# A change to a kernel

A Trainium2 kernel in raw Bass. Each change is traced through the code before it is run; then its result is given, and at the end why.

## The inputs

From the reference program:

~~~python
kernel_name = 'mk_xattn_ffn_d2_seqx_r4_43a457'
~~~

The reference program's inputs, by name, type and shape:

~~~text
x: float32 [16, 256, 256]
ctx_1024: float32 [16, 256, 256]
L0_xattn_igate_w: float32 [8, 768]
L0_xattn_igate_b: float32 [8]
L0_xattn_fgate_w: float32 [8, 768]
L0_xattn_fgate_b: float32 [8]
L0_xattn_ln_scale: float32 [256]
L0_ffn_gate_w: float32 [16, 256]
L0_ffn_Wg: float32 [16, 512, 256]
L0_ffn_Wu: float32 [16, 512, 256]
L0_ffn_Wd: float32 [16, 256, 512]
L0_ffn_Ws_g: float32 [512, 256]
L0_ffn_Ws_u: float32 [512, 256]
L0_ffn_Ws_d: float32 [256, 512]
L1_ffn_Wg: float32 [256, 8]
L1_ffn_bg: float32 [8]
L1_ffn_W1: float32 [8, 256, 1024]
L1_ffn_b1: float32 [8, 1024]
L1_ffn_W2: float32 [8, 1024, 256]
L1_ffn_b2: float32 [8, 256]
L1_ffn_gamma: float32 [256]
L1_ffn_beta: float32 [256]
~~~

## The kernel

This version passes the check below. Parts that the changes do not touch are left out, as marked.

~~~python
import numpy as np
import concourse.bass as bass
from concourse import mybir
from contextlib import ExitStack
FP = mybir.dt.float32
BF = mybir.dt.bfloat16
U32 = mybir.dt.uint32
I32 = mybir.dt.int32
FR = mybir.dt.float32r
ALU = mybir.AluOpType
ACT = mybir.ActivationFunctionType
AX = mybir.AxisListType
B, S, D, NH = 16, 256, 256, 8
N = B * S
E0, F0, CAP = 16, 512, 32
E1, H1 = 8, 1024
NT = N // 128
TS = 256
TILES = (2 * N + E1 * (TS - 1)) // TS
EPS = 1e-5
ROW = D + 2
REG = N + TS
# ... lines 23 to 25 left out
    def __init__(self, eng, sem=None, val=0):
        self.eng, self.sem, self.val, self.marked, self.t = eng, sem, val, False, 0.0
def flat(x):
    if x is None:
        return
    if isinstance(x, Handle):
        yield x
    else:
        for y in x:
            yield from flat(y)
class Program:
    def __init__(self, nc, ctx):
        self.nc, self.ctx = nc, ctx
        self.q = {e: [] for e in ("tensor", "vector", "scalar", "gpsimd", "sync")}
        self.sems = {e: ctx.enter_context(nc.semaphore(f"s_{e}")) for e in self.q}
        self.lanes = {}
        self.time = {e: 0.0 for e in self.q}
    def op(self, eng, fn, *after, cost=100):
        h = Handle(eng)
        ws = list(flat(after))
        self.time[eng] = h.t = max([self.time[eng]] + [w.t + (130 if w.eng == eng else 200) for w in ws]) + cost
        for w in ws:
            w.marked = True
        self.q[eng].append((fn, ws, h))
        return h
    def lane(self, name, n):
        if name not in self.lanes:
            self.lanes[name] = [[self.ctx.enter_context(self.nc.semaphore(f"d_{name}{i}")), 0, None]
                                for i in range(n)] + [0]
        return self.lanes[name]
# ... lines 56 to 70 left out
    def barrier(self):
        hs = []
        for e in self.q:
            own = [h for _, _, h in self.q[e] if h is not None and h.sem is None]
            hs += own[-1:]
        for l in self.lanes.values():
            hs += [x[2] for x in l[:-1] if x[2]]
        for h in hs:
            h.marked = True
        for e in self.q:
            self.q[e].append((None, hs, None))
# ... lines 82 to 109 left out
    def __init__(self, t):
        self.t, self._free, self.busy = t, [], False
    @property
    def free(self):
        return self._free
    @free.setter
    def free(self, x):
        self._free, self.busy = list(flat(x)), False
    def take(self):
        assert not self.busy, "the buffer's last users aren't queued yet"
        self.busy = True
        return self
class Ring:
    def __init__(self, slots):
        self.slots, self.i = slots, -1
    def next(self):
        self.i = (self.i + 1) % len(self.slots)
        return self.slots[self.i].take()
    def get(self):
        me = Blocked()
        while True:
            free = [x for x in self.slots if not x.busy]
            if free:
                return min(free, key=lambda x: max([h.t for h in x.free], default=0)).take()
            yield me
class Blocked:
    __slots__ = ()
def until(cond):
    me = Blocked()
    while not cond():
        yield me
def interleave(gens):
    ready = [(0.0, n, g) for n, g in enumerate(gens)]
    blocked = []
    now = 0.0
    while ready or blocked:
        assert ready, "all generators are blocked"
        ready.sort(key=lambda x: x[:2])
        t, n, g = ready.pop(0)
        now = max(now, t)
        todo = [(n, g, None)]
        moved = False
        while todo:
            n, g, last = todo.pop(0)
            try:
                got = next(g)
            except StopIteration:
                moved = True
            else:
                if isinstance(got, Blocked):
                    moved = moved or got is not last
                    blocked.append((n, g, got))
                else:
                    ready.append((max([h.t for h in flat(got)], default=now), n, g))
                    moved = True
            if moved and not todo and blocked:
                todo, blocked, moved = sorted(blocked, key=lambda x: x[0]), [], False
def pipeline(makers):
    run = []
    for make in list(makers) + [None] * 99:
        if make:
            run.append(make())
        run = [g for g in run if next(g, run) is not run]
def zip_(*gens):
    live = list(gens)
    while live:
        live = [g for g in live if next(g, live) is not live]
        if live:
            yield
class Tables:
    def __init__(self):
        self.queue, self.kind, self.n = [], None, 0
    def get(self, kind):
        me = Blocked()
        self.queue.append(me)
        while self.queue[0] is not me or (self.n and self.kind != kind):
            yield me
        self.queue.pop(0)
        self.kind = kind
        self.n += 1
    def put(self):
        self.n -= 1
def build(nc, A, out, stop=99):
    ctx = ExitStack()
    with ctx:
        P = Program(nc, ctx)
        def sem(name):
            return ctx.enter_context(nc.semaphore(name))
        def dram(name, shape, dt=FP):
            return nc.dram_tensor(name, shape, dt, kind="Internal").ap()
# ... lines 200 to 204 left out
        banks = [Slot(ctx.enter_context(nc.psum_tensor(f"pb{i}", [128, 512], FP))) for i in range(8)]
        class Mem:
            made = 0
            def __init__(self):
                self.st = ExitStack()
            def sb(self, name, shape, dt=FP):
                Mem.made += 1
                return self.st.enter_context(nc.sbuf_tensor(f"{name}_{Mem.made}", shape, dt))
            def ring(self, name, n, shape, dt=FP):
                return Ring([Slot(self.sb(f"{name}{i}", shape, dt)) for i in range(n)])
        G = Mem()
        ctx.enter_context(G.st)
        pe = lambda fn, *a, cost=100: P.op("tensor", fn, *a, cost=cost)
        dve = lambda fn, *a, n=8: P.op("vector", fn, *a, cost=60 + 1.04 * n)
        act = lambda fn, *a, n=128: P.op("scalar", fn, *a, cost=190 + 0.83 * n)
        pool = lambda fn, *a, n=150: P.op("gpsimd", fn, *a, cost=100 + 3.4 * n)
        def load(out_, in_, *a, n=8):
            return P.dma("sync", "ld", n, lambda e: e.dma_start(out_, in_), *a)
        def store(out_, in_, *a, n=4):
            return P.dma("sync", "st", n, lambda e: e.dma_start(out_, in_), *a)
        def mm(o, l, r, s, t, *a):
            return pe(lambda e: e.matmul(o, l, r, start=s, stop=t), *a,
                      cost=max(64, r.free_size()) * (4 if r.dtype == FP else 1) / 2.4)
        def tr(o, i, idn, *a):
            return pe(lambda e: e.transpose(o, i, idn), *a, cost=210)
        ident = G.sb("ident", [128, 128])
        ones = G.sb("ones", [128, 256])
        hm8 = G.sb("hm8", [128, 8])
        hm4 = G.sb("hm4", [128, 4])
        tri = G.sb("tri", [128, 128])
        stri = G.sb("stri", [128, 128])
        idxJ = G.sb("idxJ", [128, 4, E0], U32)
        wJ = G.sb("wJ", [128, 4, E0])
        c_id0 = pool(lambda e: e.memset(ident[:, :], 0.0))
        c_ones = pool(lambda e: e.memset(ones[:, :], 1.0))
        c_id = pool(lambda e: e.affine_select(out=ident[:, :], in_=ident[:, :], compare_op=ALU.not_equal, fill=1.0,
                                              base=0, pattern=[[-1, 128]], channel_multiplier=1), c_id0)
        c = None
        for j in range(4):
            c = dve(lambda e, j=j: e.tensor_copy(hm8[32 * j:32 * j + 32, :], ident[0:32, 0:8]), c_id)
        c_h8 = c
        c_a = pool(lambda e: e.affine_select(out=hm4[:, :], in_=ones[:, 0:4], compare_op=ALU.is_ge, fill=0.0,
                                             base=0, pattern=[[-32, 4]], channel_multiplier=1), c_ones)
        c_h4 = pool(lambda e: e.affine_select(out=hm4[:, :], in_=hm4[:, :], compare_op=ALU.is_ge, fill=0.0,
                                              base=31, pattern=[[32, 4]], channel_multiplier=-1), c_a)
        c_tri = pool(lambda e: e.affine_select(out=tri[:, :], in_=ones[:, 0:128], compare_op=ALU.is_ge, fill=0.0,
                                               base=0, pattern=[[1, 128]], channel_multiplier=-1), c_ones)
        c_stri = pool(lambda e: e.affine_select(out=stri[:, :], in_=ones[:, 0:128], compare_op=ALU.is_gt, fill=0.0,
                                                base=0, pattern=[[1, 128]], channel_multiplier=-1), c_ones)
        mhalf = G.sb("mhalf", [128, 1])
        c_mh = pool(lambda e: e.memset(mhalf[:, :], -0.5))
        identb = G.sb("identb", [128, 128], BF)
        maskb = G.sb("maskb", [128, 128], BF)
        c_mk = [dve(lambda e: e.tensor_copy(identb[:, :], ident[:, :]), c_id),
                dve(lambda e: e.tensor_scalar(maskb[:, :], tri[:, :], 1.0, 1e30, ALU.subtract, ALU.mult), c_tri)]
        consts = [c_id, c_ones, c_h8, c_h4, c_tri, c_stri]
        M1 = Mem()
        gw0 = M1.sb("gw0", [128, 2, 6, 8])
# ... lines 263 to 278 left out
        hmb = M1.sb("hmb", [128, 8], BF)
        z1 = pool(lambda e: e.memset(gw[:, :, :, :, :], 0.0))
        z2 = pool(lambda e: e.memset(gb[:, :, :, :], 0.0))
        ld = []
        for t, w in enumerate((A["igate_w"], A["fgate_w"])):
# ... lines 284 to 292 left out
        c_ob = dve(lambda e: e.tensor_copy(onesb[:, :], ones[:, 0:128]), c_ones)
        h = pool(lambda e: e.iota(pint[:, 0:1], [[0, 1]], base=0, channel_multiplier=1))
        h2 = pool(lambda e: e.iota(i8r[:, :], [[1, 8]], base=0, channel_multiplier=0))
        h = dve(lambda e: e.tensor_scalar(pint[:, 1:2], pint[:, 0:1], 7, None, ALU.bitwise_and), h)
        h = dve(lambda e: e.tensor_scalar(pint[:, 2:3], pint[:, 0:1], 3, 3, ALU.logical_shift_right, ALU.bitwise_and), h)
        h = dve(lambda e: e.tensor_copy(pflt[:, :], pint[:, :]), h)
        h2 = dve(lambda e: e.tensor_copy(i8q[:, :], i8r[:, :]), h2)
        c_hm = dve(lambda e: e.tensor_scalar(hmb[:, :], i8q[:, :], pflt[:, 1:2], None, ALU.is_equal), h, h2)
        c_sel = [dve(lambda e, r=r: e.tensor_scalar(sel3[:, r:r + 1], pflt[:, 2:3], float(r), None, ALU.is_equal), h) for r in range(3)]
        def later_loads():
            ws = []
            free = None
            for m, (w, k) in enumerate((("Ws_g", 2), ("Ws_u", 2), ("Ws_d", 4))):
                w = load(wsr[:, :].rearrange("p (k f) -> p k f", k=k), A[w].rearrange("(k p) f -> p k f", p=128), free)
                yield w
                h = act(lambda e, m=m: e.copy(wsh[:, m, :], wsr[:, :]), w, n=1024)
                yield h
                h2 = dve(lambda e, m=m: e.tensor_tensor(wsl[:, m, :], wsr[:, :], wsh[:, m, :], ALU.subtract), h, n=1024)
                free = h2
                ws.extend([h, h2])
                yield h2
            ws_w.extend(ws)
        ws_w = []
        ld_ln = load(lns[:, :], A["ln_scale"].rearrange("(a n) -> a n", a=1).to_broadcast([128, D]))
        h = load(rw[:, :, :], A["gate_w"].rearrange("(k p) e -> p k e", p=128))
        h = dve(lambda e: e.tensor_copy(rth[:, :, :], rw[:, :, :]), h)
        rw_w = [h, dve(lambda e: e.tensor_tensor(rtl[:, :, :], rw[:, :, :], rth[:, :, :], ALU.subtract), h)]
        rX = M1.ring("xb", 5, [128, 2, D])
        rC = M1.ring("cb", 5, [128, 2, D])
        rCT = M1.ring("cT", 5, [128, 2, S])
        rQ = M1.ring("q", 1, [128, 2, D])
        rQT = M1.ring("qT", 5, [128, 2, S])
        rqx = M1.ring("qx", 2, [128, 2, 4, S])
        small = M1.ring("sm", 8, [128, 2, 16])
        rHh = M1.ring("hTh", 2, [128, 2, 512], FR)
        rHl = M1.ring("hTl", 2, [128, 2, 512], FR)
        rX1 = M1.ring("x1", 5, [128, 2, D])
        rD = M1.ring("Dm", 4, [128, 4, 128])
        rCm = M1.ring("Cm", 3, [128, 4, 128])
        rV = M1.ring("V1", 2, [128, 2, 8, 33])
        rW = M1.ring("wV", 1, [128, 8, 33])
        rKV = M1.ring("KV", 1, [128, 2, 4, 33])
        rO = M1.ring("Oo", 2, [128, 8, 33])
        rn = M1.ring("nn", 2, [128, 3, 8])
        rh = M1.ring("hh1", 2, [128, D])
        rH = M1.ring("Ht", 2, [128, D])
        rgc = M1.ring("gc", 1, [128, 2, 2, 4, 32])
        rcols = M1.ring("cols", 2, [128, 6, 128])
        rMx = M1.ring("Mx", 2, [128, 8, S], BF)
        row = {n: M1.sb(n, [128, S]) for n in ("igr", "zr", "er", "lr", "csr", "ar", "Mr", "nMr", "tr", "eer", "wfr", "r1", "r2")}
        rowb = {n: M1.sb(n, [128, S], BF) for n in ("m1", "m2", "mr")}
        lgt = M1.sb("lgt", [128, 2, 8, E0])
        rg = M1.ring("gs", 2, [128, 512])
        rgf = M1.ring("gf", 1, [128, 512])
        rhh = M1.ring("hhs", 1, [128, 4, 512], FR)
        rhl = M1.ring("hls", 1, [128, 4, 512], FR)
        rys = M1.ring("ys", 2, [128, D])
        sm1 = M1.sb("sm1", [128, 16])
        sc = M1.sb("sc", [128, S])
        sc2 = M1.sb("sc2", [128, S])
        vals = M1.sb("vals", [128, CAP])
        ix = M1.sb("ix", [128, CAP], U32)
        ixf = M1.sb("ixf", [128, CAP])
        bof = M1.sb("bof", [128, 1])
        TB = SBk = BBk = FB = Ring(banks[0:5])
        OB1, OB2 = Ring(banks[5:7]), Ring(banks[7:8])
        tables = Tables()
        for sl in rV.slots:
            sl.free = [pool(lambda e, t=sl.t: e.memset(t[:, :, :, 32:33], 1.0))]
        def norm(src, dst, nc_, after, dst_free):
            sm = yield from small.get()
# ... lines 364 to 369 left out
            yield h
            h = pool(lambda e: e.tensor_tensor(s[:, 0:nc_, 8:9], s[:, 0:nc_, 9:10],
                     mhalf[:, :].unsqueeze(1).to_broadcast([128, nc_, 1]), ALU.pow), h, c_mh)
            yield h
# ... lines 374 to 379 left out
        BT = {}
        GR = {}
        PR = {}
        def prep(b):
            g, j = b // 4, b % 4
            rows = slice(256 * b, 256 * b + 256)
            x = yield from rX.get()
            cT = yield from rCT.get()
            cb = yield from rC.get()
            lx = load(x.t[:, :, :], A["x"][rows, :].rearrange("(c p) d -> p c d", p=128), x.free)
            lct = load(cT.t[:, :, :], A["ctxT"][:, rows].rearrange("(k p) t -> p k t", p=128), cT.free)
            lc = load(cb.t[:, :, :], A["ctx"][rows, :].rearrange("(c p) d -> p c d", p=128), cb.free)
            yield lx
            q = yield from rQ.get()
# ... lines 394 to 401 left out
            q.free = [h]
            qT = yield from rQT.get()
            hqT = act(lambda e: e.copy(qT.t[:, :, :], tv), h, qT.free, n=512)
            tb.free = [hqT]
            yield hqT
            yield from until(lambda: j == 0 or "gc" in GR.get(g, {}))
            if j == 0:
                gc = yield from rgc.get()
                GR[g] = {"gc": gc, "gates": []}
            gc = GR[g]["gc"]
            tb = yield from TB.get()
            for c in range(2):
                for k in range(4):
                    src = qT.t if k < 2 else cT.t
                    h = mm(tb.t[:, 64 * c:64 * c + 64], src[:, k % 2, 128 * c:128 * c + 128],
                           gw[:, k, :, :, :].rearrange("p t r h -> p (t r h)"), k == 0, k == 3, hqT, lct, ld_gw, tb.free)
            h = dve(lambda e: e.tensor_tensor(gc.t[:, :, :, j, :].rearrange("p t c r -> p c t r"),
                    tb.t[:, 0:128].rearrange("p (c t r) -> p c t r", c=2, t=2),
                    gb[:, :, :, :].rearrange("p t r h -> p t (r h)").unsqueeze(1).to_broadcast([128, 2, 2, 32]), ALU.add),
                    h, ld_gw, gc.free, n=128)
            tb.free = [h]
            GR[g]["gates"].append(h)
            BT[b] = dict(x=x, cb=cb, cT=cT, qT=qT, lc=lc, lct=lct, hqT=hqT)
        def group(g):
            yield from until(lambda: len(GR.get(g, {}).get("gates", [])) == 4)
            gc, gates = GR[g]["gc"], GR[g]["gates"]
            yield gates
            tb = yield from TB.get()
# ... lines 430 to 435 left out
            r = row
            rr = GR.get(g - 1, {}).get("rowrel", [])
            h1 = dve(lambda e, tb=tb: e.tensor_copy(r["igr"][:, :], tb.t[:, 0:256]), h, rr, n=256)
            h2 = dve(lambda e, tb=tb: e.tensor_copy(r["zr"][:, :], tb.t[:, 256:512]), h, rr, n=256)
# ... lines 440 to 442 left out
            yield from tables.get("exp")
            h4 = act(lambda e: e.activation(r["lr"][:, :], r["er"][:, :], ACT.Exp), h3, n=256)
            h4 = act(lambda e: e.activation(r["lr"][:, :], r["lr"][:, :], ACT.Ln, bias=ones[:, 0:1]), h4, c_ones, n=256)
            yield h4
            h5 = dve(lambda e: e.scalar_tensor_tensor(out=r["zr"][:, :], in0=r["zr"][:, :], scalar=0.0, in1=r["lr"][:, :],
# ... lines 448 to 456 left out
            h10 = dve(lambda e: e.tensor_tensor(r["tr"][:, :], r["csr"][:, :], r["Mr"][:, :], ALU.add), h8, n=256)
            h11 = act(lambda e: e.activation(r["eer"][:, :], r["tr"][:, :], ACT.Exp, scale=-1.0), h10, n=256)
            wf = r["wfr"]
            h12 = act(lambda e: e.activation(wf[:, 0:128], r["ar"][:, 0:128], ACT.Exp, bias=r["nMr"][:, 127:128]), h9)
            h13 = act(lambda e: e.activation(wf[:, 128:256], r["nMr"][:, 128:256], ACT.Exp, bias=r["Mr"][:, 127:128]), h9)
            tables.put()
            yield h9
# ... lines 464 to 468 left out
            h = dve(lambda e: e.tensor_copy(m["m2"][:, :], r["r1"][:, :]), h, n=128)
            yield h
            h = dve(lambda e: e.tensor_tensor(r["r2"][:, :], r["r1"][:, :], m["m2"][:, :], ALU.subtract), h, n=256)
            yield h
            hs = dve(lambda e: e.tensor_scalar(m["mr"][:, :], m["m1"][:, :], sel3[:, 0:1], None, ALU.mult), h, c_sel, n=128)
            yield hs
            hs = dve(lambda e: e.scalar_tensor_tensor(out=m["mr"][:, :], in0=m["m2"][:, :], scalar=sel3[:, 1:2], in1=m["mr"][:, :],
                     op0=ALU.mult, op1=ALU.add), hs, n=256)
            yield hs
            hs = dve(lambda e: e.scalar_tensor_tensor(out=m["mr"][:, :], in0=r["r2"][:, :], scalar=sel3[:, 2:3], in1=m["mr"][:, :],
                     op0=ALU.mult, op1=ALU.add), hs, n=256)
            yield hs
            Mx = yield from rMx.get()
            hmx = dve(lambda e: e.tensor_tensor(Mx.t[:, :, :], m["mr"][:, :].unsqueeze(1).to_broadcast([128, 8, S]),
                      hmb[:, :].unsqueeze(2).to_broadcast([128, 8, S]), ALU.mult), hs, c_hm, Mx.free, n=2048)
            srcs = [r["ar"][:, 0:128], r["ar"][:, 128:256], r["eer"][:, 0:128], r["eer"][:, 128:256],
                    wf[:, 0:128], wf[:, 128:256]]
            newcol = []
            cols = yield from rcols.get()
            for i0 in (0, 3):
                tb = yield from TB.get()
                for i in range(i0, i0 + 3):
                    h = tr(tb.t[:, 128 * (i - i0):128 * (i - i0) + 128], srcs[i], ident[:, :], h7, h11, h12, h13, tb.free)
                ht = h
                h = act(lambda e, i0=i0, tb=tb: e.copy(cols.t[:, i0:i0 + 3, :], tb.t[:, 0:384].rearrange("p (i t) -> p i t", i=3)),
                        h, cols.free, n=384)
                tb.free = [h]
                newcol.append(h)
                yield h
            GR[g].update(rowrel=[ht, hmx], cols=cols, newcol=newcol, Mx=Mx, hmx=hmx, users=0, ends=[])
        def expand(b):
            yield from until(lambda: b in BT)
            qx = yield from rqx.get()
            t = BT[b]
            h = []
            for hd in range(4):
                h.append(pool(lambda e, hd=hd: e.tensor_scalar(qx.t[:, :, hd, :], t["qT"].t[:, :, :], hm4[:, hd:hd + 1], None, ALU.mult),
                         t["hqT"], c_h4, qx.free, n=512))
                yield h
            t["qx"], t["hqx"] = qx, h
        def tail(b, c, hO, O, src):
            g, j = b // 4, b % 4
            G_, T_ = GR[g], BT[b]
            cols, newcol, x, x1 = G_["cols"].t, G_["newcol"], T_["x"], T_["x1"]
            jc = slice(32 * j, 32 * j + 8)
            nn = yield from rn.get()
            h0 = dve(lambda e: e.tensor_scalar(nn.t[:, 0, :], cols[:, 2 + c, jc], R32, None, ALU.mult), newcol, nn.free)
            h = dve(lambda e: e.tensor_copy(nn.t[:, 2, :], src[:, :, 32]), hO, nn.free)
            yield h
            h = dve(lambda e: e.scalar_tensor_tensor(out=nn.t[:, 1, :], in0=nn.t[:, 2, :], scalar=-1.0,
                    in1=nn.t[:, 2, :], op0=ALU.mult, op1=ALU.max), h, h0)
            yield h
            h = dve(lambda e: e.tensor_tensor(nn.t[:, 1, :], nn.t[:, 1, :], nn.t[:, 0, :], ALU.max), h)
            yield h
            h = dve(lambda e: e.tensor_scalar(nn.t[:, 1, :], nn.t[:, 1, :], R32 * 1e-6, None, ALU.add), h)
            yield h
            h = dve(lambda e: e.reciprocal(nn.t[:, 2, :], nn.t[:, 1, :]), h)
            yield h
            hh = yield from rh.get()
            h = dve(lambda e: e.tensor_tensor(hh.t[:, :].rearrange("p (h d) -> p h d", h=8), src[:, :, 0:32],
                    nn.t[:, 2, :].unsqueeze(2).to_broadcast([128, 8, 32]), ALU.mult), h, hh.free, n=256)
            nn.free, O.free = [h], [h]
            yield h
            sm, h = yield from norm(lambda c_: hh.t[:, :], None, 1, h, None)
            s = sm.t
            h = dve(lambda e: e.scalar_tensor_tensor(out=hh.t[:, :], in0=hh.t[:, :], scalar=s[:, 0, 6:7], in1=lns[:, :],
                    op0=ALU.subtract, op1=ALU.mult), h, ld_ln, n=256)
            yield h
            hx1 = dve(lambda e: e.scalar_tensor_tensor(out=x1.t[:, c, :], in0=hh.t[:, :], scalar=s[:, 0, 8:9], in1=x.t[:, c, :],
                      op0=ALU.mult, op1=ALU.add), h, x1.free, n=256)
# ... lines 539 to 551 left out
            yield h
            h1 = act(lambda e: e.copy(Hh.t[:, :, t0:t0 + 128], tv), h, Hh.free, n=256)
            yield h1
            h2 = dve(lambda e: e.tensor_tensor(Hl.t[:, :, t0:t0 + 128], tv, Hh.t[:, :, t0:t0 + 128], ALU.subtract), h1, Hl.free, n=256)
            tb.free = [h2]
            yield h2
            tb = yield from TB.get()
            n = 0
            for a_, b_ in ((Hh, rth), (Hl, rth), (Hh, rtl)):
                for k in range(2):
                    h = mm(tb.t[:, 0:E0], a_.t[:, k, t0:t0 + 128], b_[:, k, :], n == 0, n == 5, h1, h2, rw_w, tb.free)
                    n += 1
            lh = h
            yield from until(lambda: b < 8 or "lgfree" in RT)
            h = act(lambda e: e.copy(lgt[:, c, b % 8, :], tb.t[:, 0:E0]), h, RT.get("lgfree") if b >= 8 else None, n=16)
            tb.free = [h]
            RT.setdefault(b // 8, []).append(h)
            PR[b // 2]["w"] += [h1, h2]
            PR[b // 2]["lh"].append(lh)
            PR[b // 2]["x1w"].append(hx1)
            T_["xend"].append(hx1)
            if len(T_["xend"]) == 2:
                x.free = T_["xend"]
                G_["users"] += 1
                G_["ends"] += T_["xend"]
                if G_["users"] == 4:
                    G_["cols"].free = G_["ends"]
        RT = {}
        def spawn_tail(b, c, hO, O, src):
            T_ = BT[b]
            T_["tail"].append(tail(b, c, hO, O, src))
        def tails(b, c):
            yield from until(lambda: b in BT and len(BT[b].get("tail", [])) > c)
            yield from BT[b]["tail"][c]
        def attend(b):
            g, j = b // 4, b % 4
            yield from until(lambda: "hqx" in BT.get(b, {}) and "cols" in GR.get(g, {}))
            T_, G_ = BT[b], GR[g]
            cols, newcol, Mx, hmx = G_["cols"].t, G_["newcol"], G_["Mx"].t, G_["hmx"]
            cb, cT, qT, qx = T_["cb"], T_["cT"], T_["qT"], T_["qx"]
            jc = slice(32 * j, 32 * j + 8)
            T_["xend"], T_["tail"] = [], []
            T_["x1"] = yield from rX1.get()
            if b % 2 == 0:
                Hh = yield from rHh.get()
                Hl = yield from rHl.get()
                PR[b // 2] = dict(Hh=Hh, Hl=Hl, w=[], lh=[], x1w=[])
            V = yield from rV.get()
            hV = act(lambda e: e.copy(V.t[:, :, :, 0:32], cb.t[:, :, :].rearrange("p c (h d) -> p c h d", h=8)), T_["lc"], V.free, n=512)
            wV = yield from rW.get()
            hW = dve(lambda e: e.tensor_tensor(wV.t[:, :, :], V.t[:, 0, :, :],
                     cols[:, 4, jc].unsqueeze(2).to_broadcast([128, 8, 33]), ALU.mult), hV, newcol, wV.free, n=264)
            o1 = {}
            def half(c, k):
                cs_ = slice(128 * c, 128 * c + 128)
                bb = yield from BBk.get()
                mm(bb.t[:, :], identb[:, :], maskb[:, :].unsqueeze(1).to_broadcast([128, 4, 128]), True, False, c_mk, bb.free)
                hb = mm(bb.t[:, :], onesb[32 * j:32 * j + 32, :], Mx[32 * j:32 * j + 32, 4 * k:4 * k + 4, cs_], False, True, hmx, c_ob)
                yield from tables.get("exp")
                Dm = yield from rD.get()
                for hd in range(4):
                    he = act(lambda e, hd=hd: e.activation(Dm.t[:, hd, :], bb.t[:, 128 * hd:128 * hd + 128], ACT.Exp,
                             bias=cols[:, c, 32 * j + 4 * k + hd:32 * j + 4 * k + hd + 1]), hb, newcol, Dm.free)
                tables.put()
                bb.free = [he]
                D_.append((c, k, Dm, he, hb))
                yield hb
            def rest(c, k):
                yield from until(lambda: len(D_) > 2 * c + k)
                _, _, Dm, he, _ = D_[2 * c + k]
                cs_ = slice(128 * c, 128 * c + 128)
                sb_ = yield from SBk.get()
                hs = mm(sb_.t[:, :], cT.t[:, k, cs_], qx.t[:, k, :, cs_], True, True, T_["hqx"], T_["lct"], sb_.free)
                yield [hs, he]
                Cm = yield from rCm.get()
                hC = dve(lambda e: e.tensor_tensor(Cm.t[:, :, :], sb_.t[:, :].rearrange("p (h s) -> p h s", h=4),
                         Dm.t[:, :, :], ALU.mult), he, hs, Cm.free, n=512)
                sb_.free, Dm.free = [hC], [hC]
                yield hC
                if k == 0:
                    o1[c] = yield from OB1.get()
                ob = o1[c]
                for hd in range(4):
                    hh = 4 * k + hd
                    h = mm(ob.t[:, 33 * hh:33 * hh + 33], Cm.t[:, hd, :], V.t[:, c, hh, :], True, True, hC, hV, ob.free)
                Cm.free = [h]
                return hs, h
            D_ = []
            def exps():
                for c in range(2):
                    for k in range(2):
                        yield from half(c, k)
            def sums():
                ob = yield from OB2.get()
                for k in range(2):
                    h = mm(ob.t[:, 132 * k:132 * k + 132], cb.t[:, 0, 128 * k:128 * k + 128],
                           wV.t[:, 4 * k:4 * k + 4, :], True, True, hW, T_["lc"], ob.free)
                wV.free = [h]
                yield h
                KV = yield from rKV.get()
                hKV = dve(lambda e, ob=ob: e.tensor_tensor(KV.t[:, :, :, :],
                          ob.t[:, 0:264].rearrange("p (k h d) -> p k h d", k=2, h=4),
                          hm4[:, :].unsqueeze(1).unsqueeze(3).to_broadcast([128, 2, 4, 33]), ALU.mult), h, KV.free, n=264)
                ob.free = [hKV]
                T_["kvst"] = hKV
                for k in range(2):
                    hs, hO1 = yield from rest(0, k)
                yield hO1
                spawn_tail(b, 0, hO1, o1[0], o1[0].t[:, 0:264].rearrange("p (h d) -> p h d", h=8))
                for k in range(2):
                    hs, hO1 = yield from rest(1, k)
                qx.free = [hs]
                ob = yield from OB2.get()
                for k in range(2):
                    h = mm(ob.t[:, 132 * k:132 * k + 132], qT.t[:, k, 128:256], KV.t[:, k, :, :], True, True, hKV, T_["hqT"], ob.free)
                KV.free, qT.free, V.free = [h], [h, T_["hqx"]], [hO1]
                cb.free, cT.free = [hO1, hKV, hV], [hs]
                yield h
                O = yield from rO.get()
                hO = dve(lambda e: e.tensor_tensor(O.t[:, :, :], ob.t[:, 0:264].rearrange("p (h d) -> p h d", h=8),
                         cols[:, 5, jc].unsqueeze(2).to_broadcast([128, 8, 33]), ALU.mult), h, O.free, newcol, n=264)
                ob.free = [hO]
                yield hO
                hO = dve(lambda e: e.tensor_tensor(O.t[:, :, :], O.t[:, :, :],
                         o1[1].t[:, 0:264].rearrange("p (h d) -> p h d", h=8), ALU.add), hO, hO1, n=264)
                o1[1].free = [hO]
                yield hO
                spawn_tail(b, 1, hO, O, O.t[:, :, :])
                mxu = G_.setdefault("mxu", [])
                mxu.append(D_[-1][4])
                if len(mxu) == 4:
                    G_["Mx"].free = mxu
            T_["sums"] = sums()
            yield from exps()
        def attend_sums(b):
            yield from until(lambda: "sums" in BT.get(b, {}))
            yield from BT[b]["sums"]
        def shared(p):
            yield from until(lambda: len(PR.get(p, {}).get("x1w", [])) == 4)
            R = PR[p]
            hh = yield from rhh.get()
            hl = yield from rhl.get()
            yield from until(lambda: ws_w)
            yield R["w"]
            yield from tables.get("gelu")
            ws, hb, mults = [], None, []
            for f in range(4):
                hb = []
                bks = []
                for m in range(2):
# ... lines 702 to 704 left out
                    for a_, b_ in ((wsh, R["Hh"]), (wsh, R["Hl"]), (wsl, R["Hh"])):
                        for k in range(2):
                            h = mm(bk.t[:, :], a_[:, m, 512 * k + 128 * f:512 * k + 128 * f + 128], b_.t[:, k, :],
                                   n == 0, n == 5, R["w"], ws_w, bk.free)
                            n += 1
# ... lines 710 to 712 left out
                bg, bu = bks
                hg = act(lambda e, gs=gs, bg=bg: e.activation(gs.t[:, :], bg.t[:, :], ACT.Gelu), hb[0], gs.free, n=512)
                bg.free = [hg]
                if f == 3:
# ... lines 717 to 720 left out
                gs.free, bu.free = [h], [h]
                h1 = act(lambda e, gf=gf, f=f: e.copy(hh.t[:, f, :], gf.t[:, :]), h, hh.free, n=512)
                h2 = dve(lambda e, gf=gf, f=f: e.tensor_tensor(hl.t[:, f, :], gf.t[:, :], hh.t[:, f, :], ALU.subtract), h1, hl.free, n=512)
                gf.free = [h2]
# ... lines 725 to 727 left out
            for tt in range(4):
                yb = yield from FB.get()
                n = 0
                for f in range(4):
                    for a_, b_ in ((hh, wsh), (hh, wsl), (hl, wsh)):
                        hy = mm(yb.t[:, 0:256], a_.t[:, f, 128 * tt:128 * tt + 128], b_[:, 2, 256 * f:256 * f + 256],
                                n == 0, n == 11, ws, yb.free)
                        n += 1
                    yield hy
                ys = yield from rys.get()
                xs = BT[2 * p + tt // 2]["x1"]
                h = dve(lambda e, ys=ys, yb=yb, xs=xs, tt=tt: e.tensor_tensor(ys.t[:, :], yb.t[:, 0:256], xs.t[:, tt % 2, :], ALU.add),
                        hy, ys.free, R["x1w"], n=256)
# ... lines 741 to 746 left out
        def route(G8):
            yield from until(lambda: len(RT.get(G8, [])) == 16 and (G8 == 0 or "rt" in RT))
            yield from tables.get("exp")
            rt = RT.get("rt", [])
# ... lines 751 to 753 left out
            h = dve(lambda e: e.tensor_tensor(l3, l3, sm1[:, :].unsqueeze(2).to_broadcast([128, 16, E0]), ALU.subtract), h, n=256)
            h = act(lambda e: e.activation(l3, l3, ACT.Exp), h, n=256)
            tables.put()
            yield h
# ... lines 758 to 766 left out
            RT["lgfree"] = [ht_]
            h = act(lambda e, tb=tb: e.copy(sc[:, :], tb.t[:, 0:256]), ht_, rt, n=256)
            tb.free = [h]
            yield h
            for rd in range(4):
                v8, i8 = vals[:, 8 * rd:8 * rd + 8], ix[:, 8 * rd:8 * rd + 8]
                a, bb = (sc, sc2) if rd % 2 == 0 else (sc2, sc)
                h = dve(lambda e, v8=v8, a=a: e.max(v8, a[:, :]), h, rt, n=256)
                yield h
                hi = dve(lambda e, v8=v8, a=a, i8=i8: e.max_index(i8, v8, a[:, :]), h, n=256)
                if rd < 3:
                    h = dve(lambda e, v8=v8, a=a, bb=bb: e.match_replace(bb[:, :], v8, a[:, :], -1.0), h, hi, n=256)
                    yield h
            hb = dve(lambda e: e.tensor_scalar(pint[:, 1:2], pint[:, 0:1], 4, 8, ALU.logical_shift_right, ALU.logical_shift_left), c_hm, c_sel, rt)
            hb = dve(lambda e: e.tensor_scalar(bof[:, :], pint[:, 1:2], float(2048 * G8), None, ALU.add), hb)
            h = dve(lambda e: e.tensor_scalar(ixf[:, :], ix[:, :], bof[:, 0:1], None, ALU.add), hi, hb)
            yield h
            tb = yield from TB.get()
            tr(tb.t[0:32, 0:128], ixf[:, :], ident[:, :], h, tb.free)
            h1 = tr(tb.t[0:32, 128:256], vals[:, :], ident[:, :], h)
            yield h1
            for bl in range(8):
                jj, bg = bl % 4, 2 * G8 + bl // 4
                ps = slice(32 * jj, 32 * jj + 32)
                dve(lambda e, ps=ps, bg=bg, bl=bl: e.tensor_copy(idxJ[ps, bg, :], tb.t[0:32, 16 * bl:16 * bl + 16]), h1)
                h = dve(lambda e, ps=ps, bg=bg, bl=bl: e.tensor_copy(wJ[ps, bg, :], tb.t[0:32, 128 + 16 * bl:128 + 16 * bl + 16]), h1)
            tb.free = [h]
            RT["rt"] = [h, h1]
        def seq(f, items):
            for i in items:
                yield from f(i)
        def tail_seq(c):
            for b in range(B):
                yield from tails(b, c)
        interleave([seq(attend, range(B)), seq(attend_sums, range(B)), tail_seq(0), tail_seq(1),
                    seq(group, range(4)), seq(prep, range(B)), seq(expand, range(B)), later_loads(),
                    seq(route, range(2)), seq(shared, range(8))])
        P.barrier()
        M1.st.close()
        for s in banks:
            s.free = []
        M2 = Mem()
        rraw = M2.ring("wraw", 2, [128, 3, 1024])
        rwh = M2.ring("wh", 2, [128, 3, 1024], FR)
        rwl = M2.ring("wl", 2, [128, 3, 1024], FR)
        rxe = M2.ring("xe", 2, [128, 4, D])
        rxh = M2.ring("xeh", 2, [128, 2, 512], FR)
        rxl = M2.ring("xel", 2, [128, 2, 512], FR)
        rg = M2.ring("g2", 2, [128, 512])
        rgf = M2.ring("gf", 2, [128, 512])
        rhh = M2.ring("h2h", 2, [128, 4, 512], FR)
        rhl = M2.ring("h2l", 2, [128, 4, 512], FR)
        rye = M2.ring("ye", 3, [128, 4, D])
        GBK = Ring(banks[0:2])
        UBK = Ring(banks[2:4])
        TBK = Ring(banks[4:6])
        YBK = Ring(banks[6:8])
        scat = [None] * 4
        def e_weights(x):
            raw, wh, wl = rraw.next(), rwh.next(), rwl.next()
            lw = []
            for m, name in enumerate(("Wg", "Wu", "Wd")):
                lw.append(load(raw.t[:, m, :].rearrange("p (k f) -> p k f", k=4 if m == 2 else 2),
                               A[name][x].rearrange("(k p) f -> p k f", p=128), raw.free))
            out_ = []
            for m in range(3):
                h = act(lambda e, m=m: e.copy(wh.t[:, m, :], raw.t[:, m, :]), lw[m], wh.free)
                h2 = dve(lambda e, m=m: e.tensor_tensor(wl.t[:, m, :], raw.t[:, m, :], wh.t[:, m, :], ALU.subtract), h, wl.free)
                out_.append([h, h2])
            raw.free = [h, h2]
            return wh, wl, out_
        def e_gather(x):
            xe = rxe.next()
            return xe, [P.dma("gpsimd", "ga", 8, lambda e, bg=bg: e.indirect_dma_start(
                out=xe.t[:, bg, :], out_offset=None, in_=dH[:, :],
                in_offset=bass.IndirectOffsetOnAxis(ap=idxJ[:, bg, x:x + 1], axis=0)), xe.free) for bg in range(4)]
        def e_xprep(st):
# ... lines 844 to 846 left out
            for bp in range(4):
                tb = TBK.next()
                for k in range(2):
                    h = tr(tb.t[:, 128 * k:128 * k + 128], xe.t[:, bp, 128 * k:128 * k + 128], ident[:, :], ga[bp], tb.free)
                ts_ = slice(128 * bp, 128 * bp + 128)
                tv = tb.t[:, 0:256].rearrange("p (k t) -> p k t", k=2)
                h1 = act(lambda e, ts_=ts_, tv=tv: e.copy(xh.t[:, :, ts_], tv), h, xh.free)
                h2 = dve(lambda e, ts_=ts_, tv=tv: e.tensor_tensor(xl.t[:, :, ts_], tv, xh.t[:, :, ts_], ALU.subtract), h1, xl.free)
                tb.free = [h2]
# ... lines 856 to 858 left out
        def e_down(x, tt, hh, hl, hw_, w, ye):
# ... lines 860 to 862 left out
            for f in range(4):
                for a_, b_ in ((hh, wh), (hh, wl), (hl, wh)):
                    hy = mm(yb.t[:, 0:256], a_.t[:, f, 128 * tt:128 * tt + 128], b_.t[:, 2, 256 * f:256 * f + 256],
                            n == 0, n == 11, hw_, hw[2], yb.free)
                    n += 1
            h = act(lambda e: e.activation(ye.t[:, tt, :], yb.t[:, 0:256], ACT.Copy, scale=wJ[:, tt, x:x + 1]), hy, ye.free)
            yb.free = [h]
            scat[tt] = P.dma("gpsimd", "sc", 8, lambda e: e.indirect_dma_start(
# ... lines 871 to 877 left out
        for x in range(E0 + 1):
# ... lines 879 to 886 left out
            for f in range(4):
                if x < E0:
                    fs = lambda k: slice(512 * k + 128 * f, 512 * k + 128 * f + 128)
                    hb = []
                    bks = (GBK.next(), UBK.next())
                    for m, bk in enumerate(bks):
                        n = 0
                        for a_, b_ in ((wh, xh), (wl, xh), (wh, xl)):
                            for k in range(2):
                                h = mm(bk.t[:, :], a_.t[:, m, fs(k)], b_.t[:, k, :], n == 0, n == 5, hx, hw[m], bk.free)
                                n += 1
                        hb.append(h)
                    gs, gf = rg.next(), rgf.next()
                    bgk, bu = bks
                    h = act(lambda e, gs=gs, bgk=bgk: e.activation(gs.t[:, :], bgk.t[:, :], ACT.Gelu), hb[0], gs.free)
                    bgk.free = [h]
                    h = dve(lambda e, gs=gs, bu=bu, gf=gf: e.tensor_tensor(gf.t[:, :], gs.t[:, :], bu.t[:, :], ALU.mult),
                            h, hb[1], gf.free)
                    gs.free, bu.free = [h], [h]
                    h1 = act(lambda e, gf=gf, f=f, hh=hh: e.copy(hh.t[:, f, :], gf.t[:, :]), h, hh.free)
                    h2 = dve(lambda e, gf=gf, f=f, hh=hh, hl=hl: e.tensor_tensor(hl.t[:, f, :], gf.t[:, :], hh.t[:, f, :], ALU.subtract),
                             h1, hl.free)
                    gf.free = [h2]
                    hws += [h1, h2]
                if prev:
                    dn.append(e_down(x - 1, f, *prev, ye))
                if f == 1 and x + 1 < E0:
                    xp = e_xprep(gath.pop(0))
                    if x + 2 < E0:
# ... lines 916 to 962 left out
        SBK, QBK = banks[0], banks[1]
        TBK, LBK = banks[2], banks[3]
        RBK, CBK, BBK = banks[4], banks[5], banks[6]
        h0 = pool(lambda e: e.memset(zer[:, :, :], 0.0))
        hzi = pool(lambda e: e.iota(zeri[:, :, D + 1:D + 2], [[128, 2], [0, 1]], base=N, channel_multiplier=1), h0)
        h1 = pool(lambda e: e.iota(io8[:, :], [[1, 8]], base=0, channel_multiplier=0))
        hio = dve(lambda e: e.tensor_copy(io8f[:, :], io8[:, :]), h1)
        htok = pool(lambda e: e.iota(tok[:, :], [[128, NT]], base=0, channel_multiplier=1))
        runs = [[dve(lambda e: e.memset(run[:, 0, :], 0.0))]]
        ztr = store(dOUT[N:N + 256, :].rearrange("(c p) d -> p c d", p=128), zer[:, :, 0:D], h0)
        xsd = []
        def layernorm2(src, dst, w, after, dst_free):
# ... lines 975 to 978 left out
            h = dve(lambda e: e.tensor_scalar(s[:, :, 9:10], s[:, :, 7:8], EPS, None, ALU.add), h)
            h = pool(lambda e: e.tensor_tensor(s[:, :, 8:9], s[:, :, 9:10],
                     mhalf[:, :].unsqueeze(1).to_broadcast([128, 2, 1]), ALU.pow), h, c_mh)
            yield
# ... lines 983 to 986 left out
        def layer1(b):
            rows = slice(256 * b, 256 * b + 256)
            x, ct = rx.next(), rct.next()
            lx = load(x.t[:, :, :], dACC[rows, :].rearrange("(c p) d -> p c d", p=128), x.free)
            lct = load(ct.t[:, :, :], A["ctxT"][:, rows].rearrange("(k p) t -> p k t", p=128), ct.free)
            yield
            q, sb_ = rq.next(), SBK.take()
            for k in range(2):
                h = mm(sb_.t[:, 0:256], ct.t[:, k, 0:128], ct.t[:, k, :], k == 0, k == 1, lct, sb_.free)
            for k in range(2):
                h = mm(sb_.t[:, 256:384], ct.t[:, k, 128:256], ct.t[:, k, 128:256], k == 0, k == 1)
            ct.free = [h]
            s3 = rs.next()
            dve(lambda e: e.tensor_tensor(s3.t[:, 0, :], sb_.t[:, 0:128], tri[:, :], ALU.mult), h, s3.free)
            dve(lambda e: e.tensor_tensor(s3.t[:, 2, :], sb_.t[:, 256:384], tri[:, :], ALU.mult), h)
            h3 = dve(lambda e: e.tensor_copy(s3.t[:, 1, :], sb_.t[:, 128:256]), h)
# ... lines 1003 to 1106 left out
        def wload(x):
            lw1.append(load(W1[:, x, :, :], A["W1"][x].rearrange("(k p) f -> p k f", p=128), n=8))
            lw1.append(load(W2[:, x, :, :], A["W2"][x].rearrange("(k p) f -> p k f", p=128), n=8))
            yield
        def both(b):
            g = layer1(b)
            if b >= 2 and b - 2 < E1:
                yield from zip_(g, wload(b - 2))
            else:
                yield from g
# ... lines 1117 to 1181 left out
        def expert(e, name, i):
            if regs.get(name, (None, None))[0] != i:
                regs[name] = (i, e.value_load(te[0:1, 0, i:i + 1], min_val=0, max_val=E1 - 1))
            return regs[name][1]
# ... lines 1186 to 1188 left out
                def src(r):
                    return w1f[:, bass.ds(r * 2, 2), 512 * half:512 * half + 512]
                vh, vl = (w.t[:, :].rearrange("p (k f) -> p k f", k=2) for w in (wh, wl))
            else:
                def src(r):
                    return w2f[:, bass.ds(r * 2048 + 1024 * half, 1024)]
# ... lines 1195 to 1199 left out
        HI = {(1, 0): (act, "a"), (1, 1): (pool, "p"), (2, 0): (act, "a"), (2, 1): (dve, "v")}
        def x_load(i):
            xs, b1c = rxs.next(), rb1.next()
            def ldx(e):
                r = e.value_load(te[0:1, 1, i:i + 1], min_val=0, max_val=E1 * REG // TS)
                return e.dma_start(xs.t[:, :, :], dXS.rearrange("(n c p) d -> n p c d", p=128, c=2)[bass.ds(r, 1), :, :, :]
                                   .rearrange("a p c d -> (a p) c d"))
            def ldb1(e):
                r = e.value_load(te[0:1, 0, i:i + 1], min_val=0, max_val=E1 - 1)
                return e.dma_start(b1c.t[:, :], A["b1"][bass.ds(r, 1), :, :].rearrange("a p c -> (a p) c"))
            return xs, b1c, P.dma("sync", "lx", 4, ldx, xs.free), P.dma("sync", "lb", 4, ldb1, b1c.free)
        def x_prep(st):
            xs, b1c, lx, lb = st
            Tb.take()
            tv = Tb.t[:, :].rearrange("p (k t) -> p k t", k=2)
            for k in range(2):
                for c in range(2):
                    h = tr(tv[:, k, 128 * c:128 * c + 128], xs.t[:, c, 128 * k:128 * k + 128], ident[:, :], lx, Tb.free)
            xh, xl = rxh.next(), rxl.next()
            h1 = act(lambda e: e.copy(xh.t[:, :, :], tv), h, xh.free)
            h2 = dve(lambda e: e.tensor_tensor(xl.t[:, :, :], tv, xh.t[:, :, :], ALU.subtract), h1, xl.free)
            Tb.free = [h2]
            return xh, xl, b1c, lb, [h1, h2], xs, h
# ... lines 1223 to 1351 left out
STOP = 99
def kernel(**inputs):
# ... lines 1354 to 1376 left out
    for name, a in arrays.items():
        a = np.ascontiguousarray(a)
        maps["in_" + name] = a
        aps[name] = nc.dram_tensor("in_" + name, a.shape, mybir.dt.from_np(a.dtype), kind="ExternalInput").ap()
    out = nc.dram_tensor("out_0", [N, D], FP, kind="ExternalOutput").ap()
# ... lines 1382 to 1385 left out
~~~

## The check

Each version is built for the chip and then run in the instruction-level simulator with its race detector on. The run must end, and the outputs must be finite and agree with the reference within bounds. A version can fail by a data race, a semaphore race, a deadlock, NaN or inf, wrong values, a read of memory that it has not written, or a refusal by the build. The simulator fills memory that was never written with NaN and refuses most reads of bytes that still belong to an earlier tile.

## Change 1, to the kernel above

~~~diff
--- before.py
+++ after.py
@@ -502,7 +502,7 @@
             t = BT[b]
             h = []
             for hd in range(4):
-                h.append(pool(lambda e, hd=hd: e.tensor_scalar(qx.t[:, :, hd, :], t["qT"].t[:, :, :], hm4[:, hd:hd + 1], None, ALU.mult),
+                h.append(act(lambda e, hd=hd: e.activation(qx.t[:, :, hd, :], t["qT"].t[:, :, :], ACT.Copy, scale=hm4[:, hd:hd + 1]),
                          t["hqT"], c_h4, qx.free, n=512))
                 yield h
             t["qx"], t["hqx"] = qx, h
~~~

### Trace

1. The diff has one hunk, in `expand(b)`. The four `pool(... e.tensor_scalar(..., hm4[:, hd:hd + 1], None, ALU.mult))` calls become four `act(... e.activation(..., ACT.Copy, scale=hm4[:, hd:hd + 1]))` calls. Touched: `qx.t` (fp32 [128,2,4,256], ring of 2), `t["qT"].t` (fp32 [128,2,256], ring of 5), `hm4`, the completion semaphores of gpsimd and scalar, and `n=512` passed to another cost formula. The dependency list `t["hqT"], c_h4, qx.free` is unchanged.

2. Are the operands legal on the new engine? Output `qx.t[:, :, hd, :]` is [128,2,256] with a middle step of 1024 elements and a unit inner step; the input is [128,2,256]; the scale is a [128,1] fp32 SBUF operand. The Trainium skill's ScalarE page says ACTIVATE computes `func(scale * in + bias)` and that scale may be a `[128,1]` pointer. `e_down` already issues `ACT.Copy, scale=wJ[:, tt, x:x + 1]`. All operands lie in SBUF at partition 0. Legal.

3. Are the values the same? `hm4` holds 0 or 1: partition p keeps 1.0 in column p//32, by the two selects ending in `c_h4`. The fp32 product with 1 is exact and with 0 is a zero. For hd=0 partitions 0 to 31 survive, for hd=3 partitions 96 to 127, as before. No bias is passed. The result matches.

4. Could the active table be wrong for Copy? `tables` arbitrates only "exp" and "gelu". Copy is in every set as filler, according to the skill, and `e.copy` already runs on this engine without `tables.get`. An added Copy between an Exp and a Gelu therefore needs no lock.

5. Read after write on `qT`. The writer is `hqT = act(... e.copy(qT.t ...))`, now on the same engine as the reader. Does the same-engine edge get dropped? `P.op` marks every handle from `flat(after)` and stores it in `ws`; its cost line gives 130 for `w.eng == eng`, so same-engine waits are kept at that point. The emitter is left out, but other chains, such as `h4` Exp then Ln in place on `lr`, pass same-engine handles the same way. The `c_h4` wait is now cross-engine and is listed.

6. Write after read on `qx`. Trips b=0 and 1 take the two slots with empty free lists. Trip b=2 needs a slot whose `qx.free = [hs]` was set in `sums`, after `rest(1, 1)`. That `hs` is the last of four score matmuls on this slot, and matmuls complete in program order, so waiting on it covers all. Trip 15 behaves likewise. The old slot writes preceded those matmuls through `T_["hqx"]`.

7. Readers of the result: `hs = mm(... qx.t[:, k, :, cs_] ..., T_["hqx"], ...)` waits on all four handles, now scalar ones. `qT.free = [h, T_["hqx"]]` also carries all four, so the next `qT` copy waits for both the PE read and the four activations. No reader is keyed to the gpsimd engine by name.

8. Could the scalar queue lock up, since it now holds instructions waiting on PE `hs`? Every handle in a wait list exists before the instruction is queued: `Ring.get` yields while a slot is busy, and busy clears only when `free` is assigned. All edges thus point to earlier-queued work, and each queue runs in that order, so instructions cannot form a cycle.

9. Could the generators all block, through `assert ready`? The cost per call falls from 100+3.4·512 = 1841 to 190+0.83·512 = 615, and the scalar clock advances more, so `interleave` orders things differently. `expand` holds only its `qx` slot, as before, and takes no bank or table. A hold-and-wait exists elsewhere: `half` keeps "exp" while asking for `Dm`, and `route` queues behind any "gelu" request. Whether new timing reaches such a knot cannot be shown from the printed lines; `rHh` with two slots limits how far `attend` runs ahead. This remains a small risk.

10. Neighbours: the gpsimd queue loses 64 instructions, and its remaining work in this phase (the pow in `norm`) carries its own waits `h, c_mh`. No wait left with the old calls, because the same list moved over. No buffer grows.

11. The riskiest new access is the scalar read of `qT` right after the scalar write; the retained `t["hqT"]` dependency closes it. No certain fault was found; a scheduling stall at build time is the only open doubt. A pass is expected.

Verdict before the run: it passes the check (chance of passing: 91 in 100).

### Result

The version passed the check.

## Why change 1 passed

A near version failed with a data race:

~~~text
PsumBankConflict: PSUM bank conflict (core 0): PE WRITE(pb0) and the earlier PE WRITE(pb0) both use PSUM bank 0, partitions 0-31, and nothing orders them: the earlier instruction is PE instruction #77 and engine PE is only synchronized with PE instructions through #70. PSUM collision: two Tensor Engine matmuls from different row tiles (stationary operands at SBUF partitions 0 and 32, tiling mode 32x128) write the same PSUM bank quadrant (partitions 0-127 and 0-127) without ordering. The PE array runs different row tiles of one tiling mode concurrently; on trn2 this is NRT error 1004 (PSUM_COLLISION) at 4 or more fp32 columns per matmul and silently wrong sums at 1-2 columns.
[cut]
~~~

From that version to this one (the hunks that bear on the fault; 4 others are left out):

~~~diff
--- before.py
+++ after.py
@@ -496,4 +497,14 @@
                 yield h
             GR[g].update(rowrel=[ht, hmx], cols=cols, newcol=newcol, Mx=Mx, hmx=hmx, users=0, ends=[])
+        def expand(b):
+            yield from until(lambda: b in BT)
+            qx = yield from rqx.get()
+            t = BT[b]
+            h = []
+            for hd in range(4):
+                h.append(act(lambda e, hd=hd: e.activation(qx.t[:, :, hd, :], t["qT"].t[:, :, :], ACT.Copy, scale=hm4[:, hd:hd + 1]),
+                         t["hqT"], c_h4, qx.free, n=512))
+                yield h
+            t["qx"], t["hqx"] = qx, h
         def tail(b, c, hO, O, src):
             g, j = b // 4, b % 4
@@ -611,8 +622,5 @@
                 cs_ = slice(128 * c, 128 * c + 128)
                 sb_ = yield from SBk.get()
-                for hd in range(4):
-                    hr = slice(32 * hd, 32 * hd + 32)
-                    hs = mm(sb_.t[:, 128 * hd:128 * hd + 128], cT.t[hr, k, cs_], qT.t[hr, k, cs_], True, True,
-                            T_["hqT"], T_["lct"], sb_.free)
+                hs = mm(sb_.t[:, :], cT.t[:, k, cs_], qx.t[:, k, :, cs_], True, True, T_["hqx"], T_["lct"], sb_.free)
                 yield [hs, he]
                 Cm = yield from rCm.get()
~~~

The score product is where this layout can break. Each bank of scores needs four heads, and each head occupies 32 partitions of `cT` and `qT`. The passing version masks `qT` by head into `qx` with `scale=hm4[:, hd:hd + 1]` and issues one matmul over all 128 partitions, `hs = mm(sb_.t[:, :], cT.t[:, k, cs_], qx.t[:, k, :, cs_], True, True, T_["hqx"], ...)`. The zeros remove the other heads, so one instruction writes the bank and no second row tile exists.

The near version instead looped `hr = slice(32 * hd, 32 * hd + 32)` and issued four matmuls with operands at partitions 0, 32, 64 and 96, all into `sb_`. Disjoint columns did not help. The message names stationary operands at SBUF partitions 0 and 32, mode 32x128, writing one bank quadrant unordered; the pair is likely hd 0 and 1 of that loop. The deciding rule stands in the message and in the skill's PSUM page: different row tiles may not write one bank at once.

Moving the masking to the scalar engine leaves this intact, since the four activations still fill `qx` before `hs` through `T_["hqx"]`, and `qx.free = [hs]` and `qT.free = [h, T_["hqx"]]` guard reuse of both buffers.

On a chip. No chip run of this version is shown, and a pass in the simulator leaves that open.

The trace in hindsight. Steps 3, 6 and 7 decided it: same values, kept waits, and releases that cover the readers.

Step 6 says "the last of four score matmuls on this slot, and matmuls complete in program order, so waiting on it covers all"; the count of four holds, and full-height matmuls do complete in order. Step 8's "All edges thus point to earlier-queued work" holds for `op`. Recounted, 64 moved calls and costs 1841 and 615 are right. 

Step 5 rested partly on the left-out emitter, and step 9 left a generator stall open; the result settles both for this build. The trace never examined row tiles, the risk the near version shows.

To carry over. When masking for a per-head matmul moves to another engine, check that the consumer still contracts all 128 partitions in one matmul and that its waits and the buffers' release lists carry the new handles; 32-partition slices at different start partitions, in one tiling mode and writing one PSUM bank quadrant with no wait or explicit drain between them, would be unordered row tiles.
